# A change to a kernel

A Trainium2 kernel in raw Bass. Each change is traced through the code before it is run; then its result is given, and at the end why.

## The inputs

From the reference program:

~~~python
kernel_name = 'mk_adaln_ffn_d1_seqx_r4_7f282e'
_drawn_inputs = setup_inputs
def setup_inputs(seed: int=0):
    np.random.seed(seed)
    _w = jnp.asarray
    def _rec_inputs():
        import jax
        import jax.numpy as jnp
        _rk = jax.random.key(seed)
        x = -7.109e-05 + 0.9999 * jax.random.normal(jax.random.fold_in(_rk, 1), (32, 64, 1024), jnp.float32)
        _lenS = 64 - jax.random.randint(jax.random.fold_in(_rk, 7), (32,), 0, max(1, 64 // 4) + 1, jnp.int32)
        _lenS2 = 64 - jax.random.randint(jax.random.fold_in(_rk, 8), (32,), 0, max(1, 64 // 4) + 1, jnp.int32)
        itok_B_0_15 = jax.random.randint(jax.random.fold_in(_rk, 11), (32,), 0, 16, jnp.int32)
        return (x, itok_B_0_15)
    x, itok_B_0_15 = _rec_inputs()
    def _L0_cond_setup():
        import jax, jax.numpy as jnp
        import numpy as np
        B, C, T = (64, 64, 1024)
        S, D = (16, 64)
        key = jax.random.key(seed)
        k1, k2, k3 = jax.random.split(key, 3)
        x = jax.random.normal(k1, (B, C, T), dtype=jnp.float32)
        condition = jax.random.randint(k2, (B,), 0, S, dtype=jnp.int64)
        bound = float(np.sqrt(6.0 / C))
        weights = jax.random.uniform(k3, (S, C, D), dtype=jnp.float32, minval=-bound, maxval=bound)
        return {'x': x, 'condition': condition, 'weights': weights}
    _L0_cond_all = _L0_cond_setup()
    _L0_cond_in = {k: v for k, v in _L0_cond_all.items() if k in ('weights',)}
    del _L0_cond_all
    def _L0_ffn_setup():
        import jax, jax.numpy as jnp
        import numpy as np
        B, S, D, F = (4, 512, 1024, 4096)
        key = jax.random.key(seed)
        k = jax.random.split(key, 5)
        scale_in = 1.0 / np.sqrt(D)
        scale_out = 1.0 / np.sqrt(F)
        return {'input': jax.random.normal(k[0], (B, S, D), dtype=jnp.float32), 'inter_w': jax.random.normal(k[1], (D, F), dtype=jnp.float32) * scale_in, 'inter_b': jax.random.normal(k[2], (F,), dtype=jnp.float32) * 0.02, 'output_w': jax.random.normal(k[3], (F, D), dtype=jnp.float32) * scale_out, 'output_b': jax.random.normal(k[4], (D,), dtype=jnp.float32) * 0.02}
    _L0_ffn_all = _L0_ffn_setup()
    _L0_ffn_in = {k: v for k, v in _L0_ffn_all.items() if k in ('inter_w', 'inter_b', 'output_w', 'output_b')}
    del _L0_ffn_all
    return {'x': x, 'itok_B_0_15': itok_B_0_15, 'L0_cond_weights': _L0_cond_in['weights'], 'L0_ffn_inter_w': _L0_ffn_in['inter_w'], 'L0_ffn_inter_b': _L0_ffn_in['inter_b'], 'L0_ffn_output_w': _L0_ffn_in['output_w'], 'L0_ffn_output_b': _L0_ffn_in['output_b']}
def setup_inputs(seed=0):
    import zlib
    import numpy as np
    out = dict(_drawn_inputs(seed))
    spreads = {}
    factors = {'L0_ffn_inter_b': 5.585, 'L0_ffn_output_b': 3.976}
    for name, (base, spread) in spreads.items():
        noise = np.random.default_rng([zlib.crc32(name.encode()), seed]).standard_normal(out[name].shape)
        drawn = base * np.exp(spread * noise) if base else spread * noise
        out[name] = jnp.asarray(drawn.astype(out[name].dtype))
    for name, factor in factors.items():
        out[name] = (out[name] * factor).astype(out[name].dtype)
    return out
~~~

## The kernel

This version passes the check below.

~~~python
from contextlib import ExitStack
import concourse.bass as bass
from concourse import mybir
F32 = mybir.dt.float32
F32R = mybir.dt.float32r
I32 = mybir.dt.int32
ALU = mybir.AluOpType
ACT = mybir.ActivationFunctionType
P = 128
BANK = 512
KIB = 1024
BASE = 1152
PRODUCTS = 7
FRESH = (0, 1, 5)
ROLE = (0, 1, 0, 1, 0, 1, 0)
def build(nc, x, itok, cond_w, w1, b1, w2, b2, out):
    B, C, D = x.shape
    SETS = cond_w.shape[0]
    F = w1.shape[1]
    PER = P // C
    PASSES = 2
    TILES = B // PER // PASSES
    KB = D // P
    KH = KB // 2
    GROUP = 512
    NG = F // GROUP
    PAIRS = 2 * NG
    CHUNKS = 2 * PRODUCTS
    S1STEPS = NG * CHUNKS
    S2STEPS = PAIRS * PRODUCTS
    STEPS = S1STEPS + S2STEPS
    RING = 3
    LAG = 5
    WARM = 15
    HRING = 4
    TB = 4
    assert (PER, TILES, KB, NG, PASSES) == (2, 8, 8, 8, 2)
    x_tok = x.rearrange("(h j s) c t -> h (s c) j t", h=PASSES, s=PER)
    out_tok = out.rearrange("(h j s) c t -> h (s c) j t", h=PASSES, s=PER)
    cond_sets = cond_w.rearrange("s c d -> c s d")
    w1_v = w1.rearrange("(k p) f -> p k f", p=P)
    w2_v = w2.rearrange("(g k b p) d -> k b p g d", k=2, b=2, p=P)
    h_mem = nc.dram_tensor("h_mem", [PASSES, PRODUCTS, NG, P, 2 * BANK], F32, kind="Internal").ap()
    y_raw_mem = nc.dram_tensor("y_raw_mem", [KH, P, 4, BANK], F32, kind="Internal").ap()
    y_mem = nc.dram_tensor("y_mem", [PRODUCTS, P, 2, KH, BANK], F32, kind="Internal").ap()
    with ExitStack() as ctx:
        def at(name, kib, shape, dt=F32):
            return nc.alloc_sbuf_tensor_at(name, [P, *shape], dt, offset=BASE + int(kib * KIB))
        def sem(name):
            return ctx.enter_context(nc.semaphore(name))
        W11 = at("W11", 0, [PAIRS, BANK])
        W12 = at("W12", 32, [PAIRS, BANK])
        W22 = at("W22", 64, [PAIRS, BANK])
        W21 = at("W21", 96, [PAIRS, BANK])
        y = [at(f"y{i}", 16 * i, [2, KH, BANK], F32R) for i in range(PRODUCTS)]
        y_whole = {i: at(f"y_whole{i}", 16 * i + 8, [KH, BANK]) for i in (2, 3, 4, 5, 6)}
        b11 = t1_y = y_whole[2]
        b22 = y_whole[3]
        b12 = t3_y = y_whole[4]
        b21 = y_whole[5]
        t2_y = t4_y = y_whole[6]
        w1_raw = [at("w1_raw0", 112, [KB, GROUP]), at("w1_raw1", 128, [KB, GROUP])]
        c11, c12, c22, c21 = (at(n, 144 + 4 * i, [2, BANK]) for i, n in enumerate(("c11", "c12", "c22", "c21")))
        acc = at("acc", 128, [TILES, D])
        x1 = [at(f"x1_{j}", k, [D]) for j, k in enumerate((128, 132, 136, 140, 156, 216, 200, 184))]
        lhs = [at(f"lhs{i}", 160 + 4 * i, [2, BANK], F32R) for i in range(RING)]
        rhs = [at(f"rhs{i}", 172 + 4 * i, [2, BANK], F32R) for i in range(RING)]
        s4_w, s1_w, s2_w = (at(n, 172 + 4 * i, [KH, 2 * P]) for i, n in enumerate(("s4_w", "s1_w", "s2_w")))
        x0 = at("x0", 172, [TILES, D])
        y1_stage = [at(f"y1_stage{i}", 188 + 4 * i, [KB, P]) for i in range(2)]
        h_raw = [at(f"h_raw{i}", 184 + 4 * i, [2, BANK]) for i in range(HRING)]
        hs1, hs2, hs3, hs4 = (at(f"hs{i + 1}", 200 + 4 * i, [2, BANK]) for i in range(4))
        y1_in = at("y1_in", 184, [4, BANK])
        y1_out = [at(f"y1_out{i}", 192 + 4 * i, [2, BANK], F32R) for i in range(2)]
        cond_all = at("cond_all", 204, [SETS, C])[0:C]
        wdiag = at("wdiag", 208, [PASSES * TILES, P])
        b2_all = at("b2_all", 216, [D])
        b1_rows = at("b1_rows", 220, [P])
        b1_col = at("b1_col", 220.5, [F // P])
        ident = at("ident", 220.75, [F // P])
        itok_sb = at("itok_sb", 221, [B], I32)
        ones = at("ones", 96, [2 * P])
        table_ahead = at("table_ahead", 221.25, [8])
        ps = ctx.enter_context(nc.psum_tensor("ps", [P, 8, BANK], F32))
        itok_in = sem("itok_in")
        cond_in = sem("cond_in")
        b1_in = sem("b1_in")
        b2_in = sem("b2_in")
        x0_in = [sem(f"x0_in{j}") for j in range(TILES)]
        x0_half = sem("x0_half")
        x1_in = [sem(f"x1_in{j}") for j in range(TILES)]
        x_in = [sem(f"x_in{j}") for j in range(TILES)]
        w1_in = [[sem(f"w1_in{i}{k}") for k in range(2)] for i in range(2)]
        w2_in = {q: [sem(f"w2_in{q}{i}") for i in range(2)] for q in ("11", "12", "22", "21")}
        h_in = [sem(f"h_in{i}") for i in range(HRING)]
        y1_staged = [sem(f"y1_staged{i}") for i in range(2)]
        y1_back = sem("y1_back")
        y1_kept = [sem(f"y1_kept{i}") for i in range(2)]
        y_in = [sem(f"y_in{i}") for i in range(PRODUCTS)]
        c11_kept, c21_kept, c22_kept = sem("c11_kept"), sem("c21_kept"), sem("c22_kept")
        hs_kept = [sem(f"hs_kept{i + 1}") for i in range(4)]
        out_kept = [sem(f"out_kept{i}") for i in range(5)]
        out_done = sem("out_done")
        ones_made = sem("ones_made")
        wdiag_zero = sem("wdiag_zero")
        picked = [sem(f"picked_{e}") for e in ("pool", "act", "dve")]
        picked1 = sem("picked1")
        ident_zero = sem("ident_zero")
        ident_made = sem("ident_made")
        s_made = [sem(f"s_made{i + 1}") for i in range(4)]
        t_made = [sem(f"t_made{i + 1}") for i in range(4)]
        b1_turned = sem("b1_turned")
        cond_done = sem("cond_done")
        cond1_done = sem("cond1_done")
        step_done = sem("step_done")
        tile_done = sem("tile_done")
        kept_act = sem("kept_act")
        y1_taken = sem("y1_taken")
        y_hi = sem("y_hi")
        lhs_hi = sem("lhs_hi")
        rhs_hi = sem("rhs_hi")
        s1_copied = sem("s1_copied")
        p5_copied = sem("p5_copied")
        s2_copied = sem("s2_copied")
        c11_gelu, c12_gelu, c21_gelu, c22_gelu = (sem(f"{n}_gelu") for n in ("c11", "c12", "c21", "c22"))
        y1_hi = sem("y1_hi")
        b1_ready = sem("b1_ready")
        kept_dve = sem("kept_dve")
        y_t = sem("y_t")
        y_split = sem("y_split")
        lhs_lo = sem("lhs_lo")
        rhs_lo = sem("rhs_lo")
        c11_added, c12_added, c22_added = (sem(f"{n}_added") for n in ("c11", "c12", "c22"))
        hs_made = [sem(f"hs_made{i + 1}") for i in range(4)]
        b2_added = sem("b2_added")
        acc_added = sem("acc_added")
        y1_t = sem("y1_t")
        y1_split = sem("y1_split")
        block = ctx.enter_context(nc.Block())
        def blk(b):
            return slice(b * P, (b + 1) * P)
        def step1(h, g, c):
            return h * STEPS + g * CHUNKS + c
        def step2(h, j, q=0):
            return h * STEPS + S1STEPS + j * PAIRS + q
        def rhs_n(h, j, q=0):
            return h * S2STEPS + j * PAIRS + q
        def pair_of(j, q):
            return (q + PAIRS // 2) % PAIRS if j == PRODUCTS - 1 else q
        def bank1(h, g, role, p):
            return 4 * ((g + h) % 2) + 2 * role + p
        def bank2(h, j, tb):
            return 4 * ((ROLE[j] + h) % 2) + tb
        def w1_part(h, g, c):
            i, p = divmod(c, 2)
            raw = w1_raw[g % 2]
            lo, hi = slice(p * P, (p + 1) * P), slice((2 + p) * P, (3 + p) * P)
            return (raw[:, 0:KH, lo], s1_w[:, :, lo], s2_w[:, :, lo], s4_w[:, :, lo],
                    raw[:, 0:KH, hi], raw[:, KH:KB, lo], raw[:, KH:KB, hi])[i]
        def split1(s, part):
            return lhs[s % RING][:, part, :].rearrange("p (k f) -> p k f", k=KH)
        def w2_part(j, q):
            return (W11, W11, W11, W22, W12, W21, W21)[j][:, pair_of(j, q), :]
        def h_part(j, q):
            n = j * NG + q // 2
            return n % HRING, h_raw[n % HRING][:, q % 2, :]
        def y1_item(g, c):
            slot = 6 * (g - 1) + c // 2 - 1
            kb, i = divmod(slot, PRODUCTS + 2)
            return kb * PRODUCTS + i - 2 if 0 < g < NG - 1 and c in range(2, CHUNKS, 2) and i >= 2 else None
        BEHIND = (1, 1, 3, 3, 5, 5, 7, 9)
        def pick(engine, i):
            j, s = divmod(i, PER)
            which = engine.value_load(itok_sb[0:1, i:i + 1], min_val=0, max_val=SETS - 1)
            rows = slice(s * C, (s + 1) * C)
            return wdiag[rows, j:j + 1, rows], cond_all[:, bass.ds(which, 1), :]
        QUARTER = ((0, 0), (1, 1), (0, 1), (0, 1), (1, 1), (0, 0), (1, 0))
        @block.sync
        def _(sp):
            def load_w1(h, g):
                i = g % 2
                n = h * NG + g
                if n >= 2 and g >= 2:
                    sp.wait_ge(lhs_lo, step1(h, g - 2, CHUNKS))
                for k in range(2):
                    sp.dma_start(w1_raw[i][:, k * KH:(k + 1) * KH, :],
                                 w1_v[:, k * KH:(k + 1) * KH, g * GROUP:(g + 1) * GROUP]).then_inc(w1_in[i][k], 16)
            def keep(h, product, g, tile, done):
                sp.dma_start(h_mem[h, product, g], tile[:].rearrange("p b t -> p (b t)")).then_inc(done, 16)
            def keep_rest(h, g):
                n = h * NG + g + 1
                sp.wait_ge(hs_made[0], n)
                keep(h, 1, g, hs1, hs_kept[0])
                sp.wait_ge(c11_gelu, 2 * n)
                keep(h, 0, g, c11, c11_kept)
                if g == NG - 1:
                    load_h(h, HRING)
                if (h, g) == (0, 0):
                    for i in range(2):
                        sp.wait_ge(y1_staged[i], 32 * TB)
                    sp.dma_start(y1_in[:], y_raw_mem[0]).then_inc(y1_back, 16)
                sp.wait_ge(hs_made[2], n)
                keep(h, 4, g, hs3, hs_kept[2])
                sp.wait_ge(c21_gelu, 2 * n)
                keep(h, 5, g, c21, c21_kept)
                if g == NG - 1:
                    load_h(h, HRING + 1)
                sp.wait_ge(hs_made[1], n)
                keep(h, 2, g, hs2, hs_kept[1])
                sp.wait_ge(hs_made[3], n)
                keep(h, 3, g, hs4, hs_kept[3])
            def load_h(h, n):
                j, i = divmod(n, NG)
                g = (i + NG // 2) % NG if j == PRODUCTS - 1 else i
                kept = (c11_kept, hs_kept[0], hs_kept[1], hs_kept[3], hs_kept[2], c21_kept, c22_kept)[j]
                sp.wait_ge(kept, 16 * (h * NG + g + 1))
                if n >= HRING:
                    sp.wait_ge(lhs_lo, step2(h, 0, 2 * (n - HRING) + 2))
                elif h > 0:
                    sp.wait_ge(lhs_lo, step2(h - 1, PRODUCTS))
                else:
                    sp.wait_ge(y1_kept[n % 2], 16 * KH * PRODUCTS // 2)
                sp.dma_start(h_raw[n % HRING][:].rearrange("p b t -> p (b t)"), h_mem[h, j, g]).then_inc(h_in[n % HRING], 16)
            def load_w2(q, half):
                k, n = int(q[0]) - 1, int(q[1]) - 1
                tile = {"11": W11, "12": W12, "22": W22, "21": W21}[q]
                for b in range(2):
                    gs = slice(half * NG // 2, (half + 1) * NG // 2)
                    pairs = slice(half * NG + b, (half + 1) * NG, 2)
                    sp.dma_start(tile[:, pairs, :], w2_v[k, b][:, gs, n * BANK:(n + 1) * BANK]).then_inc(w2_in[q][half], 16)
            def keep_y1(item):
                kb, i = divmod(item, PRODUCTS)
                sp.wait_ge(y1_split, item + 1)
                sp.dma_start(y_mem[i][:, :, kb, :], y1_out[item % 2][:].bitcast(F32)).then_inc(y1_kept[item % 2], 16)
                if i == PRODUCTS - 1 and kb + 1 < KH:
                    sp.dma_start(y1_in[:], y_raw_mem[kb + 1]).then_inc(y1_back, 16)
            def load_x(h, j):
                sp.dma_start(acc[:, j, :], x_tok[h, :, j, :]).then_inc(x_in[j], 16)
            def store(h, j, done):
                m, n = QUARTER[j]
                cols = slice(n * BANK, (n + 1) * BANK)
                sp.dma_start(out_tok[h, :, 4 * m:4 * m + 4, cols], acc[:, 4 * m:4 * m + 4, cols]).then_inc(done, 16)
            def load_y(i):
                sp.dma_start(y[i][:].bitcast(F32), y_mem[i]).then_inc(y_in[i], 16)
            sp.dma_start(cond_all[:, 0:SETS // 2], cond_sets[:, 0:SETS // 2]).then_inc(cond_in, 16)
            sp.dma_start(x0[:, 0, 0:BANK], x_tok[0, :, 0, 0:BANK]).then_inc(x0_half, 16)
            sp.dma_start(x0[:, 0, BANK:D], x_tok[0, :, 0, BANK:D]).then_inc(x0_in[0], 16)
            for j in range(1, TILES):
                sp.dma_start(x0[:, j, :], x_tok[0, :, j, :]).then_inc(x0_in[j], 16)
            load_w1(0, 0)
            for j in range(TILES):
                if j == TILES - 2:
                    sp.wait_ge(cond_done, 2 * KB)
                sp.dma_start(x1[j][:], x_tok[1, :, j, :]).then_inc(x1_in[j], 16)
            for j in range(TILES):
                sp.wait_ge(y1_taken, 2 * (j + 1))
                n, cols = j // TB, blk(j % TB)
                for k in range(2):
                    sp.dma_start(y_raw_mem[:, :, 2 * k + n, cols].rearrange("k p t -> p k t"),
                                 y1_stage[j % 2][:, k * KH:(k + 1) * KH, :]).then_inc(y1_staged[j % 2], 16)
                if j == TB:
                    load_w1(0, 1)
            for h in range(PASSES):
                for g in range(NG):
                    if g + 1 < NG and (h, g) != (0, 0):
                        if (h, g) == (1, 0):
                            sp.wait_ge(out_kept[0], 16)
                            sp.wait_ge(out_kept[1], 16)
                        load_w1(h, g + 1)
                    if g > 0:
                        keep_rest(h, g - 1)
                    if (h, g) == (0, 2):
                        sp.dma_start(b2_all[:], b2.partition_broadcast(P)).then_inc(b2_in, 16)
                    if h == 0:
                        for c in range(CHUNKS):
                            if y1_item(g, c) is not None:
                                keep_y1(y1_item(g, c))
                    if g == NG - 1:
                        for n in range(HRING):
                            load_h(h, n)
                        sp.wait_ge(step_done, step1(h, g, 4))
                        for half in range(2):
                            load_w2("11", half)
                        sp.wait_ge(step_done, step1(h, g, 8))
                        for half in range(2):
                            load_w2("12", half)
                    sp.wait_ge(c22_gelu, 2 * (h * NG + g + 1))
                    keep(h, 6, g, c22, c22_kept)
                keep_rest(h, NG - 1)
                for n in range(HRING + 2, PRODUCTS * NG):
                    load_h(h, n)
                    if n == 6:
                        sp.wait_ge(lhs_lo, step1(h, NG - 1, CHUNKS))
                        for j in range(TB):
                            load_x(h, j)
                    if n == 7:
                        sp.wait_ge(c11_kept, 16 * (h + 1) * NG)
                        sp.wait_ge(c21_kept, 16 * (h + 1) * NG)
                        sp.wait_ge(c22_kept, 16 * (h + 1) * NG)
                        sp.wait_ge(hs_made[3], (h + 1) * NG)
                        for j in range(TB, TILES):
                            load_x(h, j)
                    if n == 8:
                        sp.wait_ge(step_done, step1(h, NG - 1, 12))
                        for half in range(2):
                            load_w2("22", half)
                    if n == 12:
                        sp.wait_ge(step_done, step1(h, NG - 1, CHUNKS))
                        for half in range(2):
                            load_w2("21", half)
                    if h == 0:
                        if n == 44:
                            sp.wait_ge(t_made[2], PAIRS)
                            sp.wait_ge(rhs_lo, rhs_n(h, 4))
                            load_y(4)
                            load_y(5)
                        if n == 46:
                            sp.wait_ge(rhs_lo, rhs_n(h, 5))
                            load_y(2)
                            load_y(3)
                        if n == 52:
                            sp.wait_ge(t_made[3], PAIRS)
                            load_y(0)
                            load_y(1)
                    if n == 45:
                        sp.wait_ge(b2_added, (h + 1) * TILES)
                        sp.wait_ge(acc_added, (h * PRODUCTS + 4) * 2)
                        store(h, 3, out_kept[0] if h == 0 else out_done)
                    if n == 47:
                        sp.wait_ge(acc_added, (h * PRODUCTS + 5) * 2)
                        store(h, 4, out_kept[2] if h == 0 else out_done)
                    if n == 54:
                        sp.wait_ge(acc_added, (h * PRODUCTS + 6) * 2)
                        store(h, 5, out_kept[1] if h == 0 else out_done)
                if h == 0:
                    sp.wait_ge(rhs_lo, rhs_n(h, 6, PAIRS // 2))
                    load_w1(1, 0)
                    m, n = QUARTER[6]
                    cols = slice(n * BANK, (n + 1) * BANK)
                    for u in range(2):
                        sp.wait_ge(acc_added, PRODUCTS * 2 - 1 + u)
                        rows = slice(4 * m + 2 * u, 4 * m + 2 * u + 2)
                        sp.dma_start(out_tok[0, :, rows, cols], acc[:, rows, cols]).then_inc(out_kept[3 + u], 16)
                    load_y(6)
            m, n = QUARTER[6]
            for tb in range(TB):
                sp.wait_ge(acc_added, (2 * PRODUCTS - 1) * 2 + tb + 1)
                cols = slice(n * BANK, (n + 1) * BANK)
                sp.dma_start(out_tok[1, :, 4 * m + tb, cols], acc[:, 4 * m + tb, cols]).then_inc(out_done, 16)
            for i in range(5):
                sp.wait_ge(out_kept[i], 16)
            sp.wait_ge(out_done, 16 * (3 + TB))
        @block.gpsimd
        def _(pool):
            pool.dma_start(itok_sb[0:1], itok.rearrange("(o b) -> o b", o=1)).then_inc(itok_in, 16)
            nc.gpsimd.memset(wdiag[0:C, :, C:P], 0.0).then_inc(wdiag_zero, 1)
            nc.gpsimd.memset(wdiag[C:P, :, 0:C], 0.0).then_inc(wdiag_zero, 1)
            nc.gpsimd.memset(ident[0:F // P], 0.0).then_inc(ident_zero, 1)
            pool.wait_ge(ident_zero, 1)
            nc.gpsimd.affine_select(out=ident[0:F // P], in_=ident[0:F // P], compare_op=ALU.not_equal, fill=1.0, base=0,
                                    pattern=[[-1, F // P]], channel_multiplier=1).then_inc(ident_made, 1)
            pool.wait_ge(itok_in, 16)
            pool.wait_ge(cond_in, 32)
            for i in range(0, TILES * PER, 3):
                to, of = pick(pool, i)
                nc.gpsimd.tensor_copy(to, of).then_inc(picked[0], 1)
            pool.wait_ge(picked[0], 6)
            def picks1(first_j, end_j):
                for i in range((TILES + first_j) * PER, (TILES + end_j) * PER):
                    to, of = pick(pool, i)
                    nc.gpsimd.tensor_copy(to, of).then_inc(picked1, 1)
                pool.wait_ge(picked1, end_j * PER)
            picks1(0, TILES)
            for h in range(PASSES):
                for g in range(NG):
                    n = h * NG + g
                    raw = w1_raw[g % 2]
                    a11, a12 = raw[:, 0:KH, 0:2 * P], raw[:, KH:KB, 0:2 * P]
                    a21, a22 = raw[:, 0:KH, 2 * P:4 * P], raw[:, KH:KB, 2 * P:4 * P]
                    for k in range(2):
                        pool.wait_ge(w1_in[g % 2][k], 16 * (n // 2 + 1))
                    if g > 0:
                        pool.wait_ge(lhs_lo, step1(h, g - 1, 4))
                    elif h > 0:
                        pool.wait_ge(step_done, step2(h - 1, PRODUCTS, -2))
                    else:
                        pool.wait_ge(cond_done, KB)
                        pool.wait_ge(lhs_lo, 2)
                    nc.gpsimd.tensor_tensor(s1_w[:], a21, a22, ALU.add).then_inc(s_made[0], 1)
                    if g > 0:
                        pool.wait_ge(lhs_lo, step1(h, g - 1, 6))
                    elif h > 0:
                        pool.wait_ge(step_done, step2(h - 1, PRODUCTS, -1))
                    else:
                        pool.wait_ge(lhs_lo, 4)
                    pool.wait_ge(s_made[0], n + 1)
                    nc.gpsimd.tensor_tensor(s2_w[:], s1_w[:], a11, ALU.subtract).then_inc(s_made[1], 1)
                    if g > 0:
                        pool.wait_ge(lhs_lo, step1(h, g - 1, 8))
                    elif h > 0:
                        pool.wait_ge(step_done, step2(h - 1, PRODUCTS))
                    else:
                        pool.wait_ge(lhs_lo, 6)
                    pool.wait_ge(s_made[1], n + 1)
                    nc.gpsimd.tensor_tensor(s4_w[:], a12, s2_w[:], ALU.subtract).then_inc(s_made[3], 1)
                    nc.gpsimd.tensor_tensor(a21, a11, a21, ALU.subtract).then_inc(s_made[2], 1)
        @block.tensor
        def _(pe):
            def cond(n):
                for j in range(n * TB, (n + 1) * TB):
                    pe.wait_ge(x0_in[j] if j else x0_half, 16)
                    for e in range(3):
                        pe.wait_ge(picked[e], len(range(e, PER * (j + 1), 3)))
                    for kb in range(KB):
                        if j == 0 and kb == KH:
                            pe.wait_ge(x0_in[0], 16)
                        if j == TB:
                            pe.wait_ge(kept_dve if kb % 2 else kept_act, kb // 2 + 1)
                        last = nc.tensor.matmul(ps[:, kb, blk(j - n * TB)], x0[:, j, blk(kb)], wdiag[:, j, :],
                                                start=True, stop=True)
                        if j == n * TB + TB - 1:
                            last.then_inc(cond_done, 1)
            def cond1(j):
                pe.wait_ge(x1_in[j], 16)
                pe.wait_ge(picked1, PER * (j + 1))
                if j == 1:
                    pe.wait_ge(b1_ready, 1)
                if j < 2:
                    pe.wait_ge(kept_act, KB)
                    pe.wait_ge(kept_dve, KB)
                else:
                    pe.wait_ge(y1_taken, 2 * (j - 1))
                for kb in range(KB):
                    last = nc.tensor.matmul(ps[:, 4 + 2 * (j % 2) + kb // KH, blk(kb % KH)], x1[j][:, blk(kb)],
                                            wdiag[:, TILES + j, :], start=True, stop=True)
                    if kb % KH == KH - 1:
                        last.then_inc(cond1_done, 1)
            def turn_b1():
                pe.wait_ge(b1_in, 16)
                pe.wait_ge(ident_made, 1)
                pe.wait_ge(kept_dve, KB)
                nc.tensor.matmul(ps[:, 7, 0:F // P], b1_rows[0:F // P], ident[0:F // P],
                                 start=True, stop=True).then_inc(b1_turned, 1)
            def first(h, g, c):
                i, p = divmod(c, 2)
                s, n = step1(h, g, c), h * NG + g
                bank = bank1(h, g, ROLE[i], p)
                if i == 0 and g >= 2:
                    pe.wait_ge(c21_gelu, 2 * (n - 2) + p + 1)
                elif i == 0 and h > 0:
                    pe.wait_ge(acc_added, (PRODUCTS if g else PRODUCTS - 1) * 2)
                elif i == 0 and g == 0:
                    pe.wait_ge(kept_dve if p else kept_act, KH + 1)
                elif i == 0:
                    pe.wait_ge(y1_taken, 2 * TILES)
                if i == 1 and h == 0 and g == 0:
                    pe.wait_ge(kept_dve if p else kept_act, KH + 2)
                if i == 1 and g >= 2:
                    pe.wait_ge(c11_added, 2 * (n - 2) + p + 1)
                if i == 2:
                    pe.wait_ge(s1_copied, 2 * n + p + 1)
                if i == 3:
                    pe.wait_ge(p5_copied, 2 * n + p + 1)
                if i == 4:
                    pe.wait_ge(s2_copied, 2 * n + p + 1)
                if i == 5:
                    pe.wait_ge(c12_added, 2 * n + p + 1)
                if i == 6:
                    pe.wait_ge(c22_added, 2 * n + p + 1)
                if g == 0 and p == 0:
                    if h > 0:
                        pe.wait_ge(y_in[i], 16)
                pe.wait_ge(lhs_lo, s + 1)
                hi, lo = split1(s, 0), split1(s, 1)
                for k in range(KH):
                    if (h, g, p) == (0, 0, 0) and k % 2 == 0:
                        pe.wait_ge(y_split, 2 * i + k // 2 + 1)
                    for u, (w, part) in enumerate(((hi, 0), (hi, 1), (lo, 0))):
                        last = nc.tensor.matmul(ps[:, bank, :], w[:, k, :], y[i][:, part, k, :],
                                                start=(i in FRESH and k == 0 and u == 0),
                                                stop=(k == KH - 1 and u == 2), skip_group_check=True)
                last.then_inc(step_done, 1)
            def second(h, j, q):
                s, r = step2(h, j, q), (j * PAIRS + q) % RING
                pe.wait_ge(lhs_lo, s + 1)
                pe.wait_ge(rhs_lo, rhs_n(h, j, q) + 1)
                for tb in range(TB):
                    if q == 0 and j >= 2 and tb % 2 == 0:
                        pe.wait_ge(acc_added, (h * PRODUCTS + j - 2) * 2 + tb // 2 + 1)
                    if q == 0 and j < 2 and tb == 0:
                        pe.wait_ge(c21_gelu, 2 * (h * NG + NG - 1 + j))
                        pe.wait_ge(c11_added, 2 * (h * NG + NG - 1 + j))
                    width = BANK if (h, j) != (PASSES - 1, PRODUCTS - 1) else BANK // 2 if q < PAIRS // 2 else BANK // 4
                    for u, (a, w) in enumerate(((0, 0), (0, 1), (1, 0))):
                        for n in range(0, BANK, width):
                            cols = slice(n, n + width)
                            last = nc.tensor.matmul(ps[:, bank2(h, j, tb), cols], lhs[s % RING][:, a, blk(tb)], rhs[r][:, w, cols],
                                                    start=(j in FRESH and q == 0 and u == 0),
                                                    stop=(q == PAIRS - 1 and u == 2), skip_group_check=True)
                    if step2(h, j, q) == PASSES * STEPS - 1:
                        last.then_inc(tile_done, 1)
                if step2(h, j, q) < PASSES * STEPS - 1:
                    last.then_inc(step_done, 1)
            pe.wait_ge(ones_made, 1)
            for i in range(WARM):
                nc.tensor.matmul(ps[:, i % 2, 0:P], ones[:, 0:P], ones[:, P:2 * P], start=True, stop=True)
            pe.wait_ge(wdiag_zero, 2)
            for n in range(2):
                cond(n)
            for h in range(PASSES):
                for g in range(NG):
                    for c in range(CHUNKS):
                        first(h, g, c)
                        if (h, g, c) == (0, 0, 0):
                            turn_b1()
                        if (h, g) == (0, 0):
                            for j in range(TILES):
                                if BEHIND[j] == c:
                                    cond1(j)
                for j in range(PRODUCTS):
                    for q in range(PAIRS):
                        second(h, j, q)
        @block.scalar
        def _(act):
            def y_keep(n):
                for kb in range(0, KB, 2):
                    act.wait_ge(cond_done, n * KB + kb + 1)
                    to = ((b11, b12), (b21, b22))[kb // KH][n]
                    nc.scalar.activation(to[:, kb % KH, :], ps[:, kb, :], ACT.Copy).then_inc(kept_act, 1)
            def y1_take(j):
                for k in range(2):
                    act.wait_ge(cond1_done, 2 * j + k + 1)
                    if j >= 2 and k == 0:
                        act.wait_ge(y1_staged[j % 2], 32 * (j // 2))
                    nc.scalar.activation(y1_stage[j % 2][:, k * KH:(k + 1) * KH, :].rearrange("p k t -> p (k t)"),
                                         ps[:, 4 + 2 * (j % 2) + k, :], ACT.Copy).then_inc(y1_taken, 1)
            def y_high(i):
                for u in range(2):
                    if i in (0, 3, 5):
                        act.wait_ge(kept_act, {0: u + 1, 3: KB, 5: KB}[i])
                        act.wait_ge(kept_dve, {0: u + 1, 3: KB, 5: KB}[i])
                    else:
                        act.wait_ge(y_t, 2 * (0, 1, 2, 0, 3, 0, 4)[i] + u - 1)
                    whole = (b11, t1_y, t2_y, b22, t3_y, b21, t4_y)[i]
                    half = slice(2 * u, 2 * u + 2)
                    nc.scalar.activation(y[i][:, 0, half, :], whole[:, half, :], ACT.Copy).then_inc(y_hi, 1)
            def high1(h, g, c):
                i, p = divmod(c, 2)
                s, n = step1(h, g, c), h * NG + g
                if s >= RING:
                    act.wait_ge(step_done, s - RING + 1)
                if i in (0, 5, 6):
                    act.wait_ge(w1_in[g % 2][i != 0], 16 * (n // 2 + 1))
                else:
                    act.wait_ge(s_made[(None, 0, 1, 3, 2)[i]], n + 1)
                nc.scalar.activation(split1(s, 0), w1_part(h, g, c), ACT.Copy).then_inc(lhs_hi, 1)
            def copy1(h, g, c, p, to, copied):
                act.wait_ge(step_done, step1(h, g, c) + 1)
                role = ROLE[c // 2]
                nc.scalar.activation(to[:, p, :], ps[:, bank1(h, g, role, p), :], ACT.Copy).then_inc(copied, 1)
            def gelu(g, m, p, tile, of, made):
                nc.scalar.activation(tile[:, p, :], of, ACT.Gelu_apprx_tanh,
                                     bias=b1_col[:, 4 * g + 2 * m + p:4 * g + 2 * m + p + 1]).then_inc(made, 1)
            def gelu_c11(h, g, p):
                act.wait_ge(c11_added, 2 * (h * NG + g) + p + 1)
                gelu(g, 0, p, c11, c11[:, p, :], c11_gelu)
            def gelu_c21(h, g, p):
                n = h * NG + g
                act.wait_ge(step_done, step1(h, g, 12 + p) + 1)
                if g > 0 and p == 0:
                    act.wait_ge(c21_kept, 16 * n)
                    act.wait_ge(hs_made[3], n)
                gelu(g, 1, p, c21, ps[:, bank1(h, g, 0, p), :], c21_gelu)
            def trail(h, g, c):
                if c == 0:
                    gelu_c11(h, g, 0)
                if c == 1:
                    gelu_c11(h, g, 1)
                    gelu_c21(h, g, 0)
                if c == 2:
                    gelu_c21(h, g, 1)
            def within(h, g, c):
                n = h * NG + g
                if c in (4, 5):
                    p = c - 4
                    if g > 0 and p == 0:
                        act.wait_ge(c11_kept, 16 * n)
                        act.wait_ge(hs_made[1], n)
                    if (h, g, p) == (1, 0, 0):
                        act.wait_ge(out_kept[2], 16)
                        act.wait_ge(out_kept[3], 16)
                    copy1(h, g, p, p, c11, s1_copied)
                if c in (6, 7):
                    p = c - 6
                    if g > 0 and p == 0:
                        act.wait_ge(c22_kept, 16 * n)
                    if (h, g, p) == (1, 0, 0):
                        act.wait_ge(out_kept[4], 16)
                    copy1(h, g, 2 + p, p, c22, p5_copied)
                if c in (8, 9):
                    copy1(h, g, c - 4, c - 8, c12, s2_copied)
                if c in (10, 11):
                    p = c - 10
                    act.wait_ge(c12_added, 2 * n + p + 1)
                    gelu(g, 0, p, c12, c12[:, p, :], c12_gelu)
                if c in (12, 13):
                    p = c - 12
                    act.wait_ge(c22_added, 2 * n + p + 1)
                    gelu(g, 1, p, c22, c22[:, p, :], c22_gelu)
            def high2(h, j, q):
                s, r = step2(h, j, q), (j * PAIRS + q) % RING
                pair = pair_of(j, q)
                half = pair * 2 // PAIRS
                slot, of = h_part(j, q)
                act.wait_ge(step_done, s - RING + 1)
                act.wait_ge(h_in[slot], 16 * ((h * PRODUCTS * NG + j * NG + q // 2) // HRING + 1))
                nc.scalar.activation(lhs[s % RING][:, 0, :], of, ACT.Copy).then_inc(lhs_hi, 1)
                if j == 0:
                    act.wait_ge(w2_in["11"][half], 32 * (h + 1))
                elif j == 3:
                    act.wait_ge(w2_in["22"][half], 32 * (h + 1))
                elif j == 5:
                    act.wait_ge(w2_in["21"][half], 32 * (h + 1))
                else:
                    act.wait_ge(t_made[{1: 0, 2: 1, 4: 2, 6: 3}[j]], h * PAIRS + pair + 1)
                nc.scalar.activation(rhs[r][:, 0, :], w2_part(j, q), ACT.Copy).then_inc(rhs_hi, 1)
            def y1_high(kb, i):
                item = kb * PRODUCTS + i
                if i == 0:
                    act.wait_ge(y1_back, 16 * (kb + 1))
                if i in (1, 2, 4, 6):
                    act.wait_ge(y1_t, 4 * kb + {1: 1, 2: 2, 4: 3, 6: 4}[i])
                if item >= 2:
                    act.wait_ge(y1_kept[item % 2], 16 * (item // 2))
                nc.scalar.activation(y1_out[item % 2][:, 0, :], y1_in[:, (0, 0, 0, 3, 1, 2, 2)[i], :], ACT.Copy).then_inc(y1_hi, 1)
            act.dma_start(cond_all[:, SETS // 2:SETS], cond_sets[:, SETS // 2:SETS]).then_inc(cond_in, 16)
            act.dma_start(b1_rows[0:F // P], b1.rearrange("(a p) -> a p", p=P)).then_inc(b1_in, 16)
            act.wait_ge(ident_made, 1)
            nc.scalar.activation(table_ahead[0:F // P, 0:1], ident[0:F // P, 0:1], ACT.Gelu_apprx_tanh)
            act.wait_ge(itok_in, 16)
            act.wait_ge(cond_in, 32)
            for i in range(1, TILES * PER, 3):
                to, of = pick(act, i)
                nc.scalar.activation(to, of, ACT.Copy).then_inc(picked[1], 1)
            y_keep(0)
            y_high(0)
            high1(0, 0, 0)
            high1(0, 0, 1)
            y_keep(1)
            y_high(1)
            for h in range(PASSES):
                for g in range(NG):
                    for c in range(CHUNKS):
                        if (h, g) != (0, 0) or c >= 2:
                            high1(h, g, c)
                        if (h, g) == (0, 0) and c in (3, 5, 7, 8, 10):
                            y_high({3: 2, 5: 3, 7: 4, 8: 5, 10: 6}[c])
                        if (h, g) == (0, 0):
                            for j in range(TILES):
                                if BEHIND[j] + 3 == c:
                                    y1_take(j)
                        if g > 0:
                            trail(h, g - 1, c)
                        within(h, g, c)
                        if h == 0 and y1_item(g, c) is not None:
                            y1_high(*divmod(y1_item(g, c), PRODUCTS))
                for j in range(PRODUCTS):
                    for q in range(PAIRS):
                        high2(h, j, q)
                        if j == 0:
                            trail(h, NG - 1, q)
        @block.vector
        def _(dve):
            def y_keep(n):
                for kb in range(1, KB, 2):
                    dve.wait_ge(cond_done, n * KB + kb + 1)
                    to = ((b11, b12), (b21, b22))[kb // KH][n]
                    nc.vector.tensor_copy(to[:, kb % KH, :], ps[:, kb, :]).then_inc(kept_dve, 1)
            def y_low(i):
                whole = (b11, t1_y, t2_y, b22, t3_y, b21, t4_y)[i]
                for u in range(2):
                    dve.wait_ge(y_hi, 2 * i + u + 1)
                    half = slice(2 * u, 2 * u + 2)
                    nc.vector.tensor_tensor(y[i][:, 1, half, :], whole[:, half, :], y[i][:, 0, half, :].bitcast(F32),
                                            ALU.subtract).then_inc(y_split, 1)
            def y_sum(to, a, b):
                for u in range(2):
                    half = slice(2 * u, 2 * u + 2)
                    nc.vector.tensor_tensor(to[:, half], a[:, half], b[:, half], ALU.subtract).then_inc(y_t, 1)
            def low1(h, g, c):
                s = step1(h, g, c)
                dve.wait_ge(lhs_hi, s + 1)
                nc.vector.tensor_tensor(split1(s, 1), w1_part(h, g, c), split1(s, 0).bitcast(F32),
                                        ALU.subtract).then_inc(lhs_lo, 1)
            def add1(h, g, c, p, tile, added):
                dve.wait_ge(step_done, step1(h, g, c) + 1)
                bank = bank1(h, g, ROLE[c // 2], p)
                nc.vector.tensor_tensor(tile[:, p, :], ps[:, bank, :], tile[:, p, :], ALU.add).then_inc(added, 1)
            def add_c11(h, g, p):
                dve.wait_ge(s1_copied, 2 * (h * NG + g) + p + 1)
                add1(h, g, 10 + p, p, c11, c11_added)
            def combine(to, a, b, op, made):
                nc.vector.tensor_tensor(to[:], a[:], b[:], op).then_inc(made, 1)
            def trail(h, g, c):
                n = h * NG + g + 1
                if c == 0:
                    add_c11(h, g, 1)
                    dve.wait_ge(c12_gelu, 2 * n)
                    dve.wait_ge(c22_gelu, 2 * n)
                    if n > 1:
                        dve.wait_ge(hs_kept[0], 16 * (n - 1))
                    combine(hs1, c12, c22, ALU.add, hs_made[0])
                if c == 2:
                    dve.wait_ge(c11_gelu, 2 * n)
                    if n > 1:
                        dve.wait_ge(hs_kept[2], 16 * (n - 1))
                    combine(hs3, c11, c12, ALU.subtract, hs_made[2])
                if c == 3:
                    dve.wait_ge(hs_made[0], n)
                    if n > 1:
                        dve.wait_ge(hs_kept[1], 16 * (n - 1))
                    combine(hs2, hs1, c11, ALU.subtract, hs_made[1])
                if c == 4:
                    dve.wait_ge(c21_gelu, 2 * n)
                    dve.wait_ge(hs_made[1], n)
                    if n > 1:
                        dve.wait_ge(hs_kept[3], 16 * (n - 1))
                    combine(hs4, c21, hs2, ALU.subtract, hs_made[3])
            def within(h, g, c):
                n = h * NG + g
                if c in (9, 10):
                    p = c - 9
                    dve.wait_ge(s2_copied, 2 * n + p + 1)
                    add1(h, g, 6 + p, p, c12, c12_added)
                if c in (11, 12):
                    p = c - 11
                    dve.wait_ge(p5_copied, 2 * n + p + 1)
                    add1(h, g, 8 + p, p, c22, c22_added)
                if c == 13:
                    add_c11(h, g, 0)
            def low2(h, j, q):
                s, r = step2(h, j, q), (j * PAIRS + q) % RING
                slot, of = h_part(j, q)
                dve.wait_ge(lhs_hi, s + 1)
                nc.vector.tensor_tensor(lhs[s % RING][:, 1, :], of, lhs[s % RING][:, 0, :].bitcast(F32),
                                        ALU.subtract).then_inc(lhs_lo, 1)
                dve.wait_ge(rhs_hi, rhs_n(h, j, q) + 1)
                nc.vector.tensor_tensor(rhs[r][:, 1, :], w2_part(j, q), rhs[r][:, 0, :].bitcast(F32),
                                        ALU.subtract).then_inc(rhs_lo, 1)
            def add2(h, j, u, tiles):
                m, n = QUARTER[j]
                if step2(h, j, PAIRS) == PASSES * STEPS:
                    dve.wait_ge(tile_done, (u + 1) * tiles)
                else:
                    dve.wait_ge(step_done, step2(h, j, PAIRS))
                if j < 2 and u == 0:
                    for i in range(TILES):
                        dve.wait_ge(x_in[i], 16 * (h + 1))
                rows = slice(4 * m + u * tiles, 4 * m + (u + 1) * tiles)
                banks = slice(bank2(h, j, u * tiles), bank2(h, j, u * tiles) + tiles)
                cols = slice(n * BANK, (n + 1) * BANK)
                nc.vector.tensor_tensor(acc[:, rows, cols], ps[:, banks, :], acc[:, rows, cols],
                                        ALU.add).then_inc(acc_added, 1)
            def add_b2(h, j):
                nc.vector.tensor_tensor(acc[:, j, :], acc[:, j, :], b2_all[:], ALU.add).then_inc(b2_added, 1)
            def combine_w2(h, n, pair):
                if n == 0:
                    dve.wait_ge(w2_in["12"][pair * 2 // PAIRS], 32 * (h + 1))
                if n == 1:
                    dve.wait_ge(w2_in["22"][pair * 2 // PAIRS], 32 * (h + 1))
                to, a, b = ((W11, W12, W11), (W11, W22, W11), (W12, W22, W12), (W21, W21, W11))[n]
                nc.vector.tensor_tensor(to[:, pair], a[:, pair], b[:, pair], ALU.subtract).then_inc(t_made[n], 1)
            def y1_sum(kb, n):
                to, a, b = ((0, 1, 0), (0, 3, 0), (1, 3, 1), (2, 2, 0))[n]
                if n == 0:
                    dve.wait_ge(y1_back, 16 * (kb + 1))
                if n in (1, 3):
                    dve.wait_ge(y1_t, 4 * kb + (1 if n == 1 else 3))
                nc.vector.tensor_tensor(y1_in[:, to, :], y1_in[:, a, :], y1_in[:, b, :], ALU.subtract).then_inc(y1_t, 1)
            def y1_low(kb, i):
                item = kb * PRODUCTS + i
                dve.wait_ge(y1_hi, item + 1)
                o = y1_out[item % 2]
                nc.vector.tensor_tensor(o[:, 1, :], y1_in[:, (0, 0, 0, 3, 1, 2, 2)[i], :], o[:, 0, :].bitcast(F32),
                                        ALU.subtract).then_inc(y1_split, 1)
            nc.vector.memset(ones[:], 1.0).then_inc(ones_made, 1)
            dve.wait_ge(itok_in, 16)
            dve.wait_ge(cond_in, 32)
            for i in range(2, TILES * PER, 3):
                to, of = pick(dve, i)
                nc.vector.tensor_copy(to, of).then_inc(picked[2], 1)
            y_keep(0)
            y_low(0)
            low1(0, 0, 0)
            low1(0, 0, 1)
            y_keep(1)
            dve.wait_ge(kept_act, KB)
            dve.wait_ge(kept_dve, KB)
            y_sum(t1_y, b12, b11)
            dve.wait_ge(b1_turned, 1)
            nc.vector.tensor_copy(b1_col[:], ps[:, 7, 0:F // P]).then_inc(b1_ready, 1)
            y_low(1)
            for h in range(PASSES):
                for g in range(NG):
                    for c in range(CHUNKS):
                        if (h, g) != (0, 0) or c >= 2:
                            low1(h, g, c)
                        if (h, g) == (0, 0):
                            if c == 3:
                                y_sum(t2_y, b22, t1_y)
                                y_low(2)
                            if c == 5:
                                y_sum(t3_y, b22, b12)
                                y_low(3)
                            if c == 7:
                                y_low(4)
                                y_sum(t4_y, b21, t2_y)
                            if c in (9, 11):
                                y_low({9: 5, 11: 6}[c])
                        if g > 0:
                            trail(h, g - 1, c)
                        if (h, g) == (1, 0) and c == 1:
                            add2(0, 6, 0, 2)
                            add2(0, 6, 1, 2)
                        within(h, g, c)
                        if h == 0 and y1_item(g, c + 1) is not None:
                            kb, i = divmod(y1_item(g, c + 1), PRODUCTS)
                            if i in (1, 2, 4, 6):
                                y1_sum(kb, {1: 0, 2: 1, 4: 2, 6: 3}[i])
                        if h == 0 and y1_item(g, c) is not None:
                            y1_low(*divmod(y1_item(g, c), PRODUCTS))
                for j in range(PRODUCTS):
                    for q in range(PAIRS):
                        low2(h, j, q)
                        if j == 0:
                            trail(h, NG - 1, q)
                        done = j * PAIRS + q - LAG
                        if 0 <= done < 3 * PAIRS:
                            combine_w2(h, done // PAIRS, done % PAIRS)
                        if 0 <= done + LAG - 2 - 5 * PAIRS < PAIRS:
                            combine_w2(h, 3, done + LAG - 2 - 5 * PAIRS)
                        if j > 0 and q in (2, 3):
                            add2(h, j - 1, q - 2, 2)
                        if j == 3 and q >= 8:
                            if q == 8:
                                dve.wait_ge(b2_in, 16)
                            add_b2(h, q - 8)
            for tb in range(TB):
                add2(1, 6, tb, 1)
_INS = ["x", "itok_B_0_15", "L0_cond_weights", "L0_ffn_inter_w", "L0_ffn_inter_b", "L0_ffn_output_w", "L0_ffn_output_b"]
def kernel(**inputs):
    import numpy as _np
    import concourse.bacc as _bacc
    from concourse import mybir as _mybir
    from concourse.bass_utils import run_bass_kernel_spmd as _run
    nc = _bacc.Bacc("TRN2", target_bir_lowering=False, num_devices=1, dynamic_dma_scratch_size=1024)
    arrays, args = {}, []
    for name in _INS:
        a = _np.ascontiguousarray(inputs[name])
        arrays[f"in_{name}_dram"] = a
        args.append(nc.dram_tensor(f"in_{name}_dram", a.shape, _mybir.dt.from_np(a.dtype), kind="ExternalInput").ap())
    out = nc.dram_tensor("out_dram", arrays["in_x_dram"].shape, F32, kind="ExternalOutput").ap()
    build(nc, *args, out)
    r = _run(nc, [arrays], core_ids=[0])
    return r.results[0]["out_dram"]
~~~

## The check

Each version is built for the chip and then run in the instruction-level simulator with its race detector on. The run must end, and the outputs must be finite and agree with the reference within bounds. A version can fail by a data race, a semaphore race, a deadlock, NaN or inf, wrong values, a read of memory that it has not written, or a refusal by the build. The simulator fills memory that was never written with NaN and refuses most reads of bytes that still belong to an earlier tile. The race detector takes semaphore waits and drains, with what follows from them, as order. Queue order serves between TensorE's matmuls and transposes, except in the row-tile case below; on another engine it does not order a compute instruction's write after an earlier compute instruction's read, whatever the distance. It also counts as data races, when nothing orders them, two engines on one PSUM bank and 32-partition quadrant, reads included; two matmuls from different row tiles of one tiling mode into one bank and quadrant; and two Pool instructions in which different Q7 cores both read or both write the same 16 partitions, the cores being counted from each operand's start partition. A wait on an engine's compute instruction covers its earlier compute instructions. Most reads of SBUF or PSUM bytes last written under another tensor's name are refused, padding included.

## Change 1, to the kernel above

~~~diff
--- before.py
+++ after.py
@@ -490,17 +490,30 @@
                     if q == 0 and j < 2 and tb == 0:
                         pe.wait_ge(c21_gelu, 2 * (h * NG + NG - 1 + j))
                         pe.wait_ge(c11_added, 2 * (h * NG + NG - 1 + j))
-                    width = BANK if (h, j) != (PASSES - 1, PRODUCTS - 1) else BANK // 2 if q < PAIRS // 2 else BANK // 4
                     for u, (a, w) in enumerate(((0, 0), (0, 1), (1, 0))):
-                        for n in range(0, BANK, width):
-                            cols = slice(n, n + width)
-                            last = nc.tensor.matmul(ps[:, bank2(h, j, tb), cols], lhs[s % RING][:, a, blk(tb)], rhs[r][:, w, cols],
-                                                    start=(j in FRESH and q == 0 and u == 0),
-                                                    stop=(q == PAIRS - 1 and u == 2), skip_group_check=True)
+                        last = nc.tensor.matmul(ps[:, bank2(h, j, tb), :], lhs[s % RING][:, a, blk(tb)], rhs[r][:, w, :],
+                                                start=(j in FRESH and q == 0 and u == 0),
+                                                stop=(q == PAIRS - 1 and u == 2), skip_group_check=True)
                     if step2(h, j, q) == PASSES * STEPS - 1:
                         last.then_inc(tile_done, 1)
                 if step2(h, j, q) < PASSES * STEPS - 1:
                     last.then_inc(step_done, 1)
+            def second_by_rows(h, j, q):
+                s, r = step2(h, j, q), (j * PAIRS + q) % RING
+                assert j not in FRESH and j >= 2
+                pe.wait_ge(lhs_lo, s + 1)
+                pe.wait_ge(rhs_lo, rhs_n(h, j, q) + 1)
+                if q == 0:
+                    pe.wait_ge(acc_added, (h * PRODUCTS + j - 1) * 2)
+                for tb in range(TB):
+                    for u, (a, w) in enumerate(((0, 0), (0, 1), (1, 0))):
+                        for half in range(2):
+                            rows = slice(half * P // 2, (half + 1) * P // 2)
+                            of = (tb + half * TB // 2) % TB
+                            last = nc.tensor.matmul(ps[:, bank2(h, j, of), :], lhs[s % RING][rows, a, blk(of)], rhs[r][rows, w, :],
+                                                    start=False, stop=(q == PAIRS - 1 and u == 2 and half != (of < TB // 2)),
+                                                    skip_group_check=True)
+                last.then_inc(step_done, 1)
             pe.wait_ge(ones_made, 1)
             for i in range(WARM):
                 nc.tensor.matmul(ps[:, i % 2, 0:P], ones[:, 0:P], ones[:, P:2 * P], start=True, stop=True)
@@ -519,7 +532,10 @@
                                     cond1(j)
                 for j in range(PRODUCTS):
                     for q in range(PAIRS):
-                        second(h, j, q)
+                        if (h, j) == (1, 3):
+                            second_by_rows(h, j, q)
+                        else:
+                            second(h, j, q)
         @block.scalar
         def _(act):
             def y_keep(n):
~~~

### Trace

1. The diff, hunk by hunk.
- Hunk 1a: `second` drops the `width` loop. Every matmul writes the whole `ps[:, bank2(h, j, tb), :]`, which differs only for (h, j) = (1, 6).
- Hunk 1b: the new `second_by_rows` uses 64-row slices of `lhs` and `rhs`, banks `bank2(h, j, of)`, waits on `lhs_lo`, `rhs_lo` and `acc_added`, and one `step_done` increment.
- Hunk 2: (h, j) = (1, 3), q = 0..15, goes to `second_by_rows`.

2. Whole-width matmuls at (1, 6).
- The output is 512 fp32 columns, one bank, the form that every other product uses.
- 6 is not in `FRESH`, so `start` is False as before, and each column receives the same three terms per q.
- `last` is still the final matmul of each tb, so `tile_done` reaches 1..4 at step 2·224−1 = 447, as `add2(1, 6, tb, 1)` expects.
- No wait was inside the removed loop. These matmuls all span 128 rows, so queue order serves.

3. Banks and issue order in `second_by_rows`. `ROLE[3] = 1` and h = 1 give `bank2 = 4*((1+1)%2) + of = of`, banks 0..3. With `of = (tb + half*2) % 4`, and each pair issued three times (u = 0, 1, 2), half 0 (rows 0:64) and half 1 (rows 64:128) write:
- tb=0: half 0 bank 0, half 1 bank 2
- tb=1: half 0 bank 1, half 1 bank 3
- tb=2: half 0 bank 2, half 1 bank 0
- tb=3: half 0 bank 3, half 1 bank 1

Every output is `ps[:, bank, :]`, all 128 partitions, so all four quadrants of the bank.

4. Are the operands legal? `lhs[..][rows, a, blk(of)]` is [64, 128] and `rhs[r][rows, w, :]` is [64, 512]. Both start at the same partition, 0 or 64, and the output starts at partition 0. The Trainium skill, "TensorE: Matmul & The Clock Gate", says that the row tile position follows the start partition of the two operands, at 0/32/64/96, and the column position follows the output's start. Starts 0 and 64 fit, so the two halves are two row tiles of one 64-row mode. Whether float32r operands are barred from row tiling, the Trainium skill does not say. A refusal at build stays a small possibility. The `assert` holds for j = 3.

5. The arithmetic. For each bank b and each u, half 0 comes at tb = b and half 1 at tb = (b+2)%4, both with `blk(of)` = `blk(b)`. The two 64-row contractions add up to the 128-row one.
- `start=False` continues the sum of product j = 1, which is in `FRESH`, has `ROLE[1] = 1` and so uses the same banks 0..3. Its first matmul per bank wrote all columns and partitions, so the written-bits are set and product 3 accumulates as before.
- `stop`: for of < 2, `half != True` selects half 1?? `True` equals 1, so `half != True` holds for half 0. For bank 0, half 0 is issued at tb=0 and half 1 at tb=2, so `stop` falls on the earlier of the two. For of ≥ 2, `half != False` holds for half 1, at tb = 0 or 1, again the earlier one.
- The flag therefore sits on a matmul that is not the last into its bank. The Trainium skill, "PSUM — Partial Sum Buffer", states that `last_mm` has no observable effect on the hardware, and `skip_group_check=True` is passed on these lines. If the writes land one after another, the values are right.

6. The waits at q = 0.
- The old waits were `acc_added` ≥ (7+3−2)·2+1 = 17 at tb=0 and 18 at tb=2. The new single wait is (7+3−1)·2 = 18.
- Count: pass 0 gives two increments for each j = 0..5 (12), and `add2(0, 6, ..)` gives 13 and 14. In pass 1, j=0 gives 15 and 16, and j=1 gives 17 and 18.
- So 18 means that both VectorE reads of banks 0..3 for product 1 are complete, which half 1's early write to bank 2 needs.
- Those adds are issued at j = 2, q = 2, 3 and need `step_done` ≥ `step2(1, 1, 16)`, which TensorE reached before j = 2. No cycle forms.
- While product 3 runs, `add2(1, 2, ..)` reads banks `4*((0+1)%2)+tb` = 4..7, disjoint from 0..3.

7. `step_done`. There is one increment per q, on the last matmul issued (tb=3, u=2, half 1), so the count per step is unchanged. `high2` waits for `step_done` ≥ s−2 before rewriting `lhs[s % 3]` and `rhs[r]`, and `add2(1, 3, ..)` waits for `step2(1, 3, 16)` = 224+112+64 = 400. The check takes a wait on an engine's compute instruction as covering its earlier compute instructions, so the slot reuse and the bank reads are ordered.

8. Do two row tiles write one bank and quadrant without order? First trip, q = 0, s = `step2(1, 3, 0)` = 384.
- Bank 0 is written by rows 0:64 at tb=0 (matmuls 1, 3, 5 of the step) and by rows 64:128 at tb=2 (matmuls 14, 16, 18).
- Bank 2 is written by rows 64:128 at tb=0 (matmuls 2, 4, 6) and by rows 0:64 at tb=2 (matmul 13 onward).
- Between them stand only the six matmuls of tb=1. The tb, u and half loops hold no `wait_ge`, no drain and no `then_inc`. The only increment is `last.then_inc(step_done, 1)` after all 24 matmuls, and TensorE does not wait on it within the step.
- The rotation by `half * TB // 2` keeps neighbours on different banks, but that gives distance in the queue and nothing more. The check lets queue order serve between TensorE instructions except across row tiles, and it counts two matmuls from different row tiles of one mode into one bank and quadrant as a race.
- The Trainium skill, "PSUM — Partial Sum Buffer", says that different row tiles cannot access one bank at the same time and that software has to synchronise them.
- Matmul 13 (rows 0:64, bank 2) against matmul 6 (rows 64:128, bank 2) is the first such pair.

9. Middle and last trips. At q = 7 (s = 391) and q = 15 (s = 399) the same 24-matmul pattern repeats with the same unordered pairs. Across steps, `lhs_lo` ≥ s+1 implies only `step_done` ≥ s−2, which covers steps up to s−3. Half 1's writes to bank 0 at tb=2 of step s−1 are therefore also unordered with half 0's at tb=0 of step s.

10. Weighing. Steps 2, 5, 6 and 7 close: shapes, sums, counts and the cross-engine waits hold, and the misplaced `stop` changes no value. A build refusal of 64-row float32r matmuls would come earlier, but no printed line or rule shows one. The unordered pair of step 8 is present on every schedule, in the first trip of product 3 in pass 1. The forecast is a data race on PSUM bank 2 between the two row tiles.

Verdict before the run: it fails with a data race (chance of passing: 7 in 100).

### Result

The version failed with a data race.

~~~text
PsumBankConflict: PSUM bank conflict (core 0): PE WRITE(ps) and the earlier PE WRITE(ps) both use PSUM bank 2, partitions 0-31, and nothing orders them: the earlier instruction is PE instruction #4758 and engine PE is only synchronized with PE instructions through #4728. PSUM collision: two Tensor Engine matmuls from different row tiles (stationary operands at SBUF partitions 64 and 0, tiling mode 64x128) write the same PSUM bank quadrant (partitions 0-127 and 0-127) without ordering. The PE array runs different row tiles of one tiling mode concurrently; on trn2 this is NRT error 1004 (PSUM_COLLISION) at 4 or more fp32 columns per matmul and silently wrong sums at 1-2 columns.
Prior Instruction I-7118 :  PE Matmult out=[dt.float32@ps_set+1024:[[4096, 128], [1, 512]]] in=[dt.float32r@rhs0_83_set+65536:[[1024, 64], [1, 512]], dt.float32r@lhs0_80_set+66304:[[1024, 64], [1, 128]]] start_tensor_calc=False stop_tensor_calc=False tile_size=(64, 128) tile_position=(64, 0) 
Current Instruction I-7125 :  PE Matmult out=[dt.float32@ps_set+1024:[[4096, 128], [1, 512]]] in=[dt.float32r@rhs0_83_set:[[1024, 64], [1, 512]], dt.float32r@lhs0_80_set+256:[[1024, 64], [1, 128]]] start_tensor_calc=False stop_tensor_calc=False tile_size=(64, 128) tile_position=(0, 0) 
~~~

## Trying a fix

Step 8 found it: I-7118 (rows 64:128, tb=0) and I-7125 (rows 0:64, tb=2) both write bank 2, and PE is synchronized only through #4728, before #4758. Step 9's pairs across steps need a wait too. Step 5's misplaced `stop` is also mended.

~~~diff
--- before.py
+++ after.py
@@ -115,4 +115,5 @@
         step_done = sem("step_done")
         tile_done = sem("tile_done")
+        rows_done = sem("rows_done")
         kept_act = sem("kept_act")
         y1_taken = sem("y1_taken")
@@ -506,5 +507,9 @@
                 if q == 0:
                     pe.wait_ge(acc_added, (h * PRODUCTS + j - 1) * 2)
+                else:
+                    pe.wait_ge(step_done, step2(h, j, q))
                 for tb in range(TB):
+                    if tb == TB // 2:
+                        pe.wait_ge(rows_done, q + 1)
                     for u, (a, w) in enumerate(((0, 0), (0, 1), (1, 0))):
                         for half in range(2):
@@ -512,6 +517,8 @@
                             of = (tb + half * TB // 2) % TB
                             last = nc.tensor.matmul(ps[:, bank2(h, j, of), :], lhs[s % RING][rows, a, blk(of)], rhs[r][rows, w, :],
-                                                    start=False, stop=(q == PAIRS - 1 and u == 2 and half != (of < TB // 2)),
+                                                    start=False, stop=(q == PAIRS - 1 and u == 2 and half == (of < TB // 2)),
                                                     skip_group_check=True)
+                    if tb == TB // 2 - 1:
+                        last.then_inc(rows_done, 1)
                 last.then_inc(step_done, 1)
             pe.wait_ge(ones_made, 1)
~~~

Within tb = 0, 1 and within tb = 2, 3 each bank belongs to one row tile. `rows_done` orders the two phases, and `step_done` ≥ 384+q orders each step after the previous one. Both waits count matmuls already issued, so no deadlock or uncounted increment arises. The extra semaphore should fit. The remaining risk is a later fault hidden by this one, or a check that handles row tiles differently. Chance of passing: 90 in 100.

The patched version passed the check.

The run confirms that no unordered row-tile pair remained to report; the patched version was not run on a chip. The waits cure the fault but order more than the banks need: tb=2 waits for tb=1's matmuls, and each new step for the previous step's tb=3. A signal after every tb, with each tb waiting only for the one two places earlier in issue order, across steps too, would be narrower. The `stop` mend and the whole-width hunk were not tested alone.

## Why change 1 failed

Different row tiles of one tiling mode that write one PSUM bank and quadrant need a wait or a drain between them. The rule comes from the message and from the Trainium skill, "PSUM — Partial Sum Buffer". In the passing kernel `second` used all 128 rows, so queue order protected it.

By the page a chip raises error 1004 if the writes overlap; whether six matmuls between them prevent that is not run.

The trace in hindsight. The forecast was right. Step 8 decided it and named the reported pair.

Step 5 opens with a false reading of `stop` and corrects it at once: `half != True` selects half 0, not half 1. Its conclusion stands, since the flag falls on the earlier writer of each bank.

Step 4 left open a refusal of 64-row float32r matmuls; the message prints them built with `tile_size=(64, 128)`. The patched version supports step 5's sums in the simulator only. Step 9's cross-step pair was not reported, as the run stopped earlier.

To carry over. When a change splits a matmul into row tiles that write shared PSUM banks, list for each bank and quadrant the writers from each tile, within a step and across steps, and look for a semaphore wait or a drain on TensorE between writers from different tiles. Rotating the banks gives queue distance, not order.
